# A change to a kernel

A Trainium2 kernel in raw Bass. Each change is traced through the code before it is run; then its result is given, and at the end why.

## The inputs

From the reference program:

~~~python
kernel_name = 'mk_seq_postln_d1_jaxref_r8_7f67aa'
~~~

The reference program's inputs, by name, type and shape:

~~~text
L0_attn_X: float32 [1, 1024, 256]
L0_attn_W_in: float32 [768, 256]
L0_attn_b_in: float32 [768]
L0_attn_W_out: float32 [256, 256]
L0_attn_b_out: float32 [256]
L0_ffn_gate_w: float32 [256, 8]
L0_ffn_fc1_w: float32 [8, 256, 256]
L0_ffn_fc1_b: float32 [8, 256]
L0_ffn_fc2_w: float32 [8, 256, 256]
L0_ffn_fc2_b: float32 [8, 256]
L0_ffn_alpha: float32 [8]
~~~

## The kernel

This version passes the check below. Parts that the changes do not touch are left out, as marked.

~~~python
from contextlib import ExitStack
import numpy as np
import concourse.bass as bass
from concourse import mybir
ALU = mybir.AluOpType
ACT = mybir.ActivationFunctionType
AX_X = mybir.AxisListType.X
F32 = mybir.dt.float32
F32R = mybir.dt.float32r
P = 128
ROPE_THETA = 10000.0
# ... lines 12 to 19 stand in the diff
    E = expert_w.shape[0]
    ROT = 2 * rope_tok.shape[-1]
    HALF = rope_tok.shape[-1]
    NH = S // 512
    TPH = T // NH
    assert (D, KD, NH, E, T) == (256, 2, 2, 8, 8)
    with ExitStack() as ctx:
        def sb(name, shape, dt=F32):
            return ctx.enter_context(nc.sbuf_tensor(name, shape, dt))
        def sem(name):
            return ctx.enter_context(nc.semaphore(name))
        ps = ctx.enter_context(nc.psum_tensor("ps", [P, 8, 512], F32))
        xT = sb("xT", [P, KD, S])
# ... lines 33 to 50 stand in the diff
        wkv_lo = sb("wkv_lo", [P, KD, 2 * D], F32R)
        wq_hi = sb("wq_hi", [P, KD, D + ROT], F32R)
        wq_lo = sb("wq_lo", [P, KD, D + ROT], F32R)
        kv = sb("kv", [P, T, 2 * D])
        ksq = sb("ksq", [P, T])
# ... lines 56 to 61 left out
        qa = sb("qa", [P, NH, 512])
        qb = sb("qb", [P, NH, 512])
        qT = sb("qT", [P, KD, S])
        gT_hi = sb("gT_hi", [P, KD, S], F32R)
        gT_lo = sb("gT_lo", [P, KD, S], F32R)
        z = sb("z", [P, T, D])
        acc = sb("acc", [P, T, D])
        x1 = sb("x1", [P, T, D])
        rot_a, rot_b = (x1[:, i * T // 2:(i + 1) * T // 2, :].rearrange("p t (u r) -> p (t u) r", r=ROT)
                        for i in range(2))
        stats = sb("stats", [P, T, 6])
# ... lines 73 to 78 stand in the diff
        gpad = sb("gpad", [P, KD, P], F32R)
        lgT = sb("lgT", [2 * E, S])
        lgp = sb("lgp", [P, T, 2 * E])
        lg = sb("lg", [P, T, E])
        lg2 = sb("lg2", [P, T, E])
# ... lines 84 to 86 left out
        which = sb("which", [P, 2, T])
# ... lines 88 to 90 left out
        comb = sb("comb", [P, T, E])
        comb_p = sb("comb_p", [P, T, 2 * E])
        combT = sb("combT", [2 * E, S], F32R)
        b2_hi = sb("b2_hi", [2 * E, D], F32R)
        b2_lo = sb("b2_lo", [2 * E, D], F32R)
# ... lines 96 to 141 stand in the diff
                for slot in range(2):
                    sp.wait_ge(w2_ok, pair * 2 + (slot - 1))
                    sp.dma_start(wraw[:, slot, :], expert_w[bass.ds(pair * 2 + slot, 1)].squeeze(0))\
                      .then_inc(l_exp[slot], 16)
            for j in range(T // 2):
                sp.wait_ge(out_ok, 2 * j + 2)
                sp.dma_start(out[2 * j * P:(2 * j + 2) * P, :].rearrange("(t p) d -> p t d", p=P),
                             z[:, 2 * j:2 * j + 2, :]).then_inc(stored, 16)
            sp.wait_ge(stored, 16 * (T // 2))
        @block.gpsimd
        def _(pool):
            g = nc.gpsimd
            g.memset(ident[:], 0.0).then_inc(ident0, 1)
            g.memset(zero[:], 0.0).then_inc(const_ok, 1)
            g.memset(eps[:], LN_EPS).then_inc(const_ok, 1)
            g.memset(raw(gpad[:]), 0.0).then_inc(gpad0, 1)
            pool.wait_ge(ident0, 1)
# ... lines 159 to 193 stand in the diff
                cols = slice(part * 2 * D, (part + 1) * 2 * D)
                src = wraw[:, slot, cols]
                g.tensor_tensor(w_hi[:, slot, cols], src, zero[:].to_broadcast([P, 2 * D]),
                                ALU.add).then_inc(w_part, 1)
                pool.wait_ge(w_part, n_parts)
                g.tensor_tensor(w_lo[:, slot, cols], src, raw(w_hi[:, slot, cols]), ALU.subtract).then_inc(ok, 1)
            pool.wait_ge(const_ok, 1)
            for e in range(2):
                pool.wait_ge(l_exp[e], 16)
                split(e, 0, 2 * e + 1, w1_ok)
                split(e, 1, 2 * e + 2, w2_ok)
            with pool.Fori(1, E // 2) as pair:
# ... lines 206 to 249 stand in the diff
                             bias=eps[:]).then_inc(sd_ok, 1)
            def x1_high(t):
                act.wait_ge(x1T_mm, t + 1)
# ... lines 253 to 277 stand in the diff
                a.copy(lgT[:, half(n)], ps[0:2 * E, 4 + n, :]).then_inc(lgT_ok, 1)
            gelu(0, 0, 1, b1[:, 0, :])
            gelu(0, 1, 0, b1[:, 0, :])
            act.wait_ge(lgp_mm, 1)
            a.copy(lgp[:], ps[:, 6, 0:T * 2 * E].rearrange("p (t c) -> p t c", t=T)).then_inc(lgp_ok, 1)
            gelu(0, 1, 1, b1[:, 0, :])
            act.wait_ge(gap_ok, 1)
            a.activation(th[:], gap[:], ACT.Tanh, scale=0.5).then_inc(th_ok, 1)
            for n in range(NH):
                for m in range(KD):
                    gelu(1, n, m, b1[:, 1, :])
            for c in range(2):
                act.wait_ge(combT_mm, c + 1)
                a.copy(combT[:, half(c)], ps[0:2 * E, 6 + c, :]).then_inc(combT_ok, 1)
            with act.Fori(1, E // 2) as pair:
                e0 = pair * 2
                a.copy(b1_now[:], b1[:, bass.ds(e0, 2), :]).then_inc(b1_ok, 1)
                act.wait_ge(b1_ok, pair)
                for slot in range(2):
                    for n in range(NH):
                        for m in range(KD):
                            gelu(e0 + slot, n, m, b1_now[:, slot, :])
            for j in range(T // 2):
# ... lines 301 to 319 stand in the diff
                dve.wait_ge(knorm_ok, n + 1)
# ... lines 321 to 348 stand in the diff
                                       in1=rT[:, 0, half(n)], op0=ALU.add, op1=ALU.mult).then_inc(qab_ok, 1)
# ... lines 350 to 362 stand in the diff
            dve.wait_ge(acol_ok, 1)
            for k in range(KD):
                v.tensor_scalar(wo_hi[:, k, :], wout[:, k, :], acol[:, k:k + 1], None,
                                ALU.mult).then_inc(wo_hi_ok, 1)
            for k in range(KD):
                dve.wait_ge(wo_hi_ok, k + 1)
# ... lines 369 to 396 stand in the diff
                                raw(fT_hi[:, :, tile(t)]), ALU.subtract).then_inc(x1_lo_ok, 1)
# ... lines 398 to 413 stand in the diff
                i = 2 * n + m
                dve.wait_ge(g_hi_ok, e * 4 + (i + 1))
                v.tensor_tensor(gT_lo[:, m, half(n)], h[:, i, :], raw(gT_hi[:, m, half(n)]),
                                ALU.subtract).then_inc(g_lo_ok, 1)
            def combine(e, n, first=False):
                for j in (2 * n, 2 * n + 1):
                    dve.wait_ge(y_mm, e * 4 + (j + 1))
                    if not first:
                        dve.wait_ge(y_ok, e * 4 + (j - 3))
                    for t in (2 * j, 2 * j + 1):
                        w = comb[:, t, e:e + 1] if isinstance(e, int) else comb[:, t, bass.ds(e, 1)]
                        last = v.scalar_tensor_tensor(
                            out=acc[:, t, :], in0=ps[:, 4 + j, (t % 2) * D:(t % 2 + 1) * D], scalar=w,
                            in1=(x1 if first else acc)[:, t, :], op0=ALU.mult, op1=ALU.add)
                    last.then_inc(y_ok, 1)
            g_low(0, 0, 0)
            g_low(0, 0, 1)
            g_low(0, 1, 0)
            steps = [0]
            def step(ins):
                steps[0] += 1
                ins.then_inc(route, 1)
# ... lines 436 to 442 stand in the diff
                step(v.reduce_max(top[:, k, :], src[:], axis=AX_X))
                step(v.tensor_tensor(hit[:], src[:], per_tile(top[:, k, :]), ALU.is_equal))
                step(v.tensor_tensor(hit[:], hit[:], order_b, ALU.mult))
                step(v.reduce_max(which[:, k, :], hit[:], axis=AX_X))
                step(v.tensor_tensor(sel[:, k, :, :], order_b, per_tile(which[:, k, :]), ALU.is_equal))
            largest(0, lg)
            step(v.scalar_tensor_tensor(out=lg2[:], in0=sel[:, 0, :, :], scalar=MASKED, in1=lg[:],
                                        op0=ALU.mult, op1=ALU.add))
            largest(1, lg2)
            v.tensor_tensor(gap[:], top[:, 0, :], top[:, 1, :], ALU.subtract).then_inc(gap_ok, 1)
            g_low(0, 1, 1)
            dve.wait_ge(th_ok, 1)
            v.tensor_scalar(wt[:, 0, :], th[:], 0.5, 0.5, ALU.mult, ALU.add)
            step(v.tensor_scalar(wt[:, 1, :], th[:], -0.5, 0.5, ALU.mult, ALU.add))
# ... lines 457 to 463 stand in the diff
            combine(0, 0, first=True)
            for m in range(KD):
                g_low(1, 0, m)
            combine(0, 1, first=True)
            for m in range(KD):
                g_low(1, 1, m)
            combine(1, 0)
            for i, j in enumerate((2, 3, 0, 1)):
                dve.wait_ge(bias_mm, i + 1)
                dve.wait_ge(y_ok, 4 + j + 1 if j < 2 else j + 1)
                for t in (2 * j, 2 * j + 1):
                    last = v.tensor_tensor(acc[:, t, :], ps[:, 4 + j, (t % 2) * D:(t % 2 + 1) * D],
                                           acc[:, t, :], ALU.add)
                last.then_inc(bias_ok, 1)
            dve.wait_ge(bias_ok, 4)
            with dve.Fori(1, E // 2) as pair:
                e0 = pair * 2
                for slot in range(2):
                    for m in range(KD):
                        g_low(e0 + slot, 0, m)
                    combine(e0 + (slot - 1), 1)
                    for m in range(KD):
                        g_low(e0 + slot, 1, m)
                    combine(e0 + slot, 0)
            def last_stats(j):
                dve.wait_ge(y_ok, 4 * (E - 1) + j + 1)
                for t in (2 * j, 2 * j + 1):
                    v.bn_stats(stats[:, t, :], acc[:, t, :]).then_inc(stats2_ok, 1)
# ... lines 492 to 514 stand in the diff
                for k, (lh, ll, rh, rl) in enumerate(terms):
                    nc.tensor.matmul(dst, lh, rh, start=k == 0, stop=False)
# ... lines 517 to 530 stand in the diff
                        pe.wait_ge(kv_ok, 4 + bank + 1)
                    product(ps[:, bank, :], [(wq_hi[:, k, tile(m)], wq_lo[:, k, tile(m)],
                                              fT_hi[:, k, half(n)], fT_lo[:, k, half(n)]) for k in range(KD)])\
                        .then_inc(q_mm, 1)
            pe.wait_ge(wq_lo_ok, 1)
            q_half(0)
            pe.wait_ge(kv_ok, T)
            for t in range(T):
                pe.wait_ge(kv_prod, t + 1)
                pe.wait_ge(krec_ok, t // TPH + 1)
                for k in range(KD):
                    last = nc.tensor.matmul(ps[:, 2 + k, 0:1], z[:, t, tile(k)], krec[:, t:t + 1],
                                            start=t == 0, stop=t == T - 1)
            last.then_inc(a_mm, 1)
# ... lines 545 to 551 stand in the diff
                    pe.wait_ge(z_ok, t - 3)
                product(ps[:, 4 + t % 4, 0:D], [(gT_hi[:, k, tile(t)], gT_lo[:, k, tile(t)],
                                                 wo_hi[:, k, :], wo_lo[:, k, :]) for k in range(KD)])\
                    .then_inc(o_mm, 1)
            def x1_transpose(t):
                pe.wait_ge(x1_ok, t + 1)
                if t >= 2:
                    pe.wait_ge(x1_lo_ok, t - 1)
                for k in range(KD):
                    last = nc.tensor.transpose(ps[:, 2 + t % 2, tile(k)], x1[:, t, tile(k)], ident[:])
                last.then_inc(x1T_mm, 1)
            def fc1(e, slot, n):
                for m in range(KD):
                    if not isinstance(e, int) or e > 0:
                        pe.wait_ge(h_ok, e * 4 + (2 * n + m - 3))
                    product(ps[:, 2 * n + m, :],
# ... lines 568 to 574 stand in the diff
                    if not isinstance(e, int) or e > 0:
                        pe.wait_ge(y_ok, e * 4 + (j - 3))
                    for t in (2 * j, 2 * j + 1):
                        last = product(ps[:, 4 + j, (t % 2) * D:(t % 2 + 1) * D],
                                       [(gT_hi[:, k, tile(t)], gT_lo[:, k, tile(t)],
# ... lines 580 to 593 stand in the diff
                for k in range(KD):
                    nc.tensor.matmul(ps[:, 4 + n, :], gpad[:, k, :], fT_hi[:, k, half(n)], start=k == 0, stop=False)
                    last = nc.tensor.matmul(ps[:, 4 + n, :], gpad[:, k, :], fT_lo[:, k, half(n)],
                                            start=False, stop=k == KD - 1)
                last.then_inc(lg_mm, 1)
            fc1(0, 0, 1)
            pe.wait_ge(lgT_ok, 2)
            for t in range(T):
                last = nc.tensor.transpose(ps[:, 6, t * 2 * E:(t + 1) * 2 * E], lgT[:, tile(t)],
                                           ident[0:2 * E, 0:2 * E])
# ... lines 604 to 611 stand in the diff
            pe.wait_ge(comb_p_ok, 1)
            pe.wait_ge(y_ok, 4)
            for t in range(T):
                last = nc.tensor.transpose(ps[0:2 * E, 6 + t // 4, tile(t % 4)], comb_p[:, t, :], ident[:])
                if t % 4 == 3:
                    last.then_inc(combT_mm, 1)
            pe.wait_ge(w2_ok, 2)
# ... lines 619 to 621 left out
            for j in (2, 3, 0, 1):
                if j < 2:
                    pe.wait_ge(y_ok, 4 + j + 1)
                for t in (2 * j, 2 * j + 1):
                    dst = ps[:, 4 + j, (t % 2) * D:(t % 2 + 1) * D]
                    nc.tensor.matmul(dst, combT[:, tile(t)], b2_hi[:], start=True, stop=False)
                    last = nc.tensor.matmul(dst, combT[:, tile(t)], b2_lo[:], start=False, stop=True)
                last.then_inc(bias_mm, 1)
            with pe.Fori(1, E // 2) as pair:
                e0 = pair * 2
                for slot in range(2):
                    pe.wait_ge(w1_ok, e0 + (slot + 1))
# ... lines 634 to 637 left out
                    pe.wait_ge(w2_ok, e0 + (slot + 1))
                    fc2(e0 + slot, slot, 0)
            fc2(E - 1, 1, 1)
def kernel(**inputs):
# ... lines 642 to 645 left out
    S, D = x.shape
    T, KD, ROT = S // P, D // P, D // 2
    def blocks(m):
        return m.reshape(-1, P, m.shape[-1]).transpose(1, 0, 2)
    w_in, b_in = a["attn_W_in"], a["attn_b_in"]
    swap = np.arange(ROT) ^ 1
    w_q = np.concatenate([w_in[:D], w_in[:ROT][swap]])
    b_q = np.concatenate([b_in[:D], b_in[:ROT][swap]]).reshape(-1, P).T
    inv_freq = (np.float32(1.0) / np.float32(ROPE_THETA) ** (np.arange(0, ROT, 2, dtype=np.float32)
                                                             / np.float32(ROT))).astype(np.float32)
    angle = np.arange(S, dtype=np.float32)[:, None] * inv_freq[None, :]
    cos, sin = np.cos(angle), np.sin(angle)
    rope_tok = np.stack([t.reshape(T, P, ROT // 2).transpose(1, 0, 2) for t in (cos, sin)], axis=1)
    sign = np.where(np.arange(ROT) % 2 == 0, -1.0, 1.0).astype(np.float32)
    rope_t = np.stack([np.repeat(cos, 2, axis=1).T, np.repeat(sin, 2, axis=1).T * sign[:, None]], axis=1)
# ... lines 661 to 683 stand in the diff
    for name, value in arrays.items():
        value = np.ascontiguousarray(value)
        send[f"in_{name}"] = value
        args.append(nc.dram_tensor(f"in_{name}", value.shape, F32, kind="ExternalInput").ap())
    out = nc.dram_tensor("out", (S, D), F32, kind="ExternalOutput")
    layer_kernel(nc, *args, out.ap())
    result = run_bass_kernel_spmd(nc, [send], core_ids=[0])
    return result.results[0]["out"].reshape(1, S, D)
~~~

## The check

Each version is built for the chip and then run in the instruction-level simulator with its race detector on. The run must end, and the outputs must be finite and agree with the reference within bounds. A version can fail by a data race, a semaphore race, a deadlock, NaN or inf, wrong values, a read of memory that it has not written, or a refusal by the build. The simulator fills memory that was never written with NaN and refuses most reads of bytes that still belong to an earlier tile.

## Change 1, to the kernel above

~~~diff
--- before.py
+++ after.py
@@ -12,8 +12,9 @@
 LN_EPS = 1e-5
 NORM_FLOOR = 1e-12
 MASKED = -3.0e38
-def layer_kernel(nc, x_tok, x_t, w_kv_t, w_q_t, w_out_t, b_kv, b_q, b_out, rope_tok, rope_t,
-                 gate_w, expert_w, fc1_b, fc2_b, alpha, tie_order, out):
+WARM_LOADS = 16
+def layer_kernel(nc, x_tok, x_t, w_kv_t, w_q_t, w_out_t, b_rows, rope_tok, rope_t,
+                 columns, expert_w, fc2_b, out):
     _, T, D = x_tok.shape
     S = T * P
     KD = D // P
@@ -33,18 +34,19 @@
         wkv = sb("wkv", [P, KD, 2 * D])
         wq = sb("wq", [P, KD, D + ROT])
         wout = sb("wout", [P, KD, D])
-        bkv = sb("bkv", [P, 2 * D])
-        bq = sb("bq", [P, 3])
-        bout = sb("bout", [P, D])
+        brow = sb("brow", [P, 3 * D])
+        bkv, bout = brow[:, 0:2 * D], brow[:, 2 * D:3 * D]
         rtok = sb("rtok", [P, 2, T, HALF])
         rT = sb("rT", [P, 2, S])
-        gw = sb("gw", [P, KD, E])
         wraw = sb("wraw", [P, 2, 4 * D])
-        b1 = sb("b1", [P, E, KD])
+        cols = sb("cols", [P, columns.shape[1]])
+        bq = cols[:, 0:3]
+        gw = cols[:, 3:3 + KD * E].rearrange("p (k e) -> p k e", k=KD)
+        b1 = cols[:, 3 + KD * E:3 + 2 * KD * E].rearrange("p (e k) -> p e k", k=KD)
+        alp = cols[:, 3 + 2 * KD * E:3 + 2 * KD * E + E]
+        order = cols[:, 3 + 2 * KD * E + E:3 + 2 * KD * E + 2 * E]
         b1_now = sb("b1_now", [P, 2, KD])
         b2 = sb("b2", [2 * E, D])
-        alp = sb("alp", [P, E])
-        order = sb("order", [P, E])
         fT_hi = sb("fT_hi", [P, KD, S], F32R)
         fT_lo = sb("fT_lo", [P, KD, S], F32R)
         wkv_hi = sb("wkv_hi", [P, KD, 2 * D], F32R)
@@ -73,6 +75,7 @@
         mv = sb("mv", [P, T, 2])
         sd = sb("sd", [P, T])
         rstd = sb("rstd", [P, T])
+        shift = sb("shift", [P, T])
         ident = sb("ident", [P, P])
         eps = sb("eps", [P, 1])
         zero = sb("zero", [P, 1])
@@ -96,46 +99,68 @@
         w_hi = sb("w_hi", [P, 2, 4 * D], F32R)
         w_lo = sb("w_lo", [P, 2, 4 * D], F32R)
         h = kv[:, 0:2 * NH, :]
-        l_wkv, l_wq, l_wout, l_bkv, l_bq, l_bout, l_rtok, l_rT, l_small, l_x = (
-            sem(f"l_{n}") for n in "wkv wq wout bkv bq bout rtok rT small x".split())
+        l_wq, l_wout, l_brow, l_rtok, l_rT, l_cols, l_b2, l_x = (
+            sem(f"l_{n}") for n in "wq wout brow rtok rT cols b2 x".split())
+        l_wkv = [sem(f"l_wkv{k}") for k in range(KD)]
         l_xT = [sem(f"l_xT{c}") for c in range(4)]
         l_exp = [sem(f"l_exp{slot}") for slot in range(2)]
         stored = sem("stored")
         wkv_hi_ok, wkv_lo_ok, xT_hi_ok, xT_lo_ok, wq_hi_ok, wq_lo_ok = (
             sem(n) for n in "wkv_hi_ok wkv_lo_ok xT_hi_ok xT_lo_ok wq_hi_ok wq_lo_ok".split())
-        kv_mm, kv_ok, rot_parts, rot_ok, kv_prod, ksq_ok, knorm_ok, kfloor_ok, krec_ok = (
-            sem(n) for n in "kv_mm kv_ok rot_parts rot_ok kv_prod ksq_ok knorm_ok kfloor_ok krec_ok".split())
+        kv_mm, kv_ok, rot_parts, rot_ok, vrot_parts, vrot_ok, kv_prod, ksq_ok, knorm_ok, kfloor_ok, krec_ok = (
+            sem(n) for n in "kv_mm kv_ok rot_parts rot_ok vrot_parts vrot_ok kv_prod ksq_ok knorm_ok kfloor_ok krec_ok".split())
         q_mm, qab_ok, q_rot_ok, q_pass_ok, q_hi_ok, q_lo_ok = (
             sem(n) for n in "q_mm qab_ok q_rot_ok q_pass_ok q_hi_ok q_lo_ok".split())
         a_mm, acol_ok, wo_hi_ok, wo_lo_ok = (sem(n) for n in "a_mm acol_ok wo_hi_ok wo_lo_ok".split())
-        o_mm, res_dbl, res_ok, z_ok, stats_ok, mv_ok, sd_ok, rstd_ok, x1_ok, x1T_mm, x1_hi_ok, x1_lo_ok = (
-            sem(n) for n in "o_mm res_dbl res_ok z_ok stats_ok mv_ok sd_ok rstd_ok x1_ok x1T_mm x1_hi_ok x1_lo_ok".split())
+        o_mm, res_dbl, res_ok, z_ok, stats_ok, mv_ok, sd_ok, rstd_ok, shift_ok, x1_ok, x1T_mm, x1_hi_ok, x1_lo_ok = (
+            sem(n) for n in "o_mm res_dbl res_ok z_ok stats_ok mv_ok sd_ok rstd_ok shift_ok x1_ok x1T_mm x1_hi_ok x1_lo_ok".split())
         ident0, ident_ok, gpad0, gate_hi_ok, gate_ok, b2_hi_ok, b2_ok = (
             sem(n) for n in "ident0 ident_ok gpad0 gate_hi_ok gate_ok b2_hi_ok b2_ok".split())
         lg_mm, lgT_ok, lgp_mm, lgp_ok, route, gap_ok, th_ok, comb_p_ok, combT_mm, combT_ok, bias_mm, bias_ok = (
             sem(n) for n in "lg_mm lgT_ok lgp_mm lgp_ok route gap_ok th_ok comb_p_ok combT_mm combT_ok bias_mm bias_ok".split())
-        const_ok, b1_ok, w_part, w1_ok, w2_ok, fc1_mm, h_ok, g_hi_ok, g_lo_ok, y_mm, y_ok = (
-            sem(n) for n in "const_ok b1_ok w_part w1_ok w2_ok fc1_mm h_ok g_hi_ok g_lo_ok y_mm y_ok".split())
-        stats2_ok, mv2_ok, sd2_ok, rstd2_ok, out_ok = (
-            sem(n) for n in "stats2_ok mv2_ok sd2_ok rstd2_ok out_ok".split())
+        const_ok, b1_ok, w_part, w1_ok, w2_ok, h_ok, g_hi_ok, g_lo_ok, y_mm, y_ok = (
+            sem(n) for n in "const_ok b1_ok w_part w1_ok w2_ok h_ok g_hi_ok g_lo_ok y_mm y_ok".split())
+        fc1_mm = [sem(f"fc1_mm{n}") for n in range(NH)]
+        stats2_ok, mv2_ok, sd2_ok, rstd2_ok, shift2_ok, out_ok = (
+            sem(n) for n in "stats2_ok mv2_ok sd2_ok rstd2_ok shift2_ok out_ok".split())
         def raw(part):
             return part.bitcast(F32)
         def half(n):
             return slice(n * 512, (n + 1) * 512)
         def tile(t):
             return slice(t * P, (t + 1) * P)
+        POOL_ROTATES = ((0, 2), (2, 3), (4, 6), (6, 7))
+        DVE_ROTATES = (3, 7)
+        def pairs(ap):
+            return ap.rearrange("p t (i c) -> p t i c", c=2)
+        def rotary_product(t0, t1, part, c):
+            tiles = slice(t0, t1)
+            return (pairs((rot_a, rot_b)[part][:, tiles, :])[:, :, :, c],
+                    pairs(kv[:, tiles, 0:ROT])[:, :, :, c if part == 0 else 1 - c], rtok[:, part, tiles, :])
+        def rotary_sum(t0, t1, c):
+            tiles = slice(t0, t1)
+            return (pairs(kv[:, tiles, 0:ROT])[:, :, :, c], pairs(rot_a[:, tiles, :])[:, :, :, c],
+                    pairs(rot_b[:, tiles, :])[:, :, :, c])
         block = ctx.enter_context(nc.Block())
         @block.sync
         def _(sp):
-            sp.dma_start(wkv[:], w_kv_t).then_inc(l_wkv, 16)
-            for c in range(4):
-                cols = slice(c * 256, (c + 1) * 256)
-                sp.dma_start(xT[:, :, cols], x_t[:, :, cols]).then_inc(l_xT[c], 16)
+            def load_x_t(c):
+                part = slice(c * 256, (c + 1) * 256)
+                sp.dma_start(xT[:, :, part], x_t[:, :, part]).then_inc(l_xT[c], 16)
+            sp.dma_start(wkv[:, 0, :], w_kv_t[:, 0, :]).then_inc(l_wkv[0], 16)
+            load_x_t(0)
+            sp.dma_start(wkv[:, 1, :], w_kv_t[:, 1, :]).then_inc(l_wkv[1], 16)
+            load_x_t(1)
+            sp.dma_start(brow[:], b_rows.partition_broadcast(P)).then_inc(l_brow, 16)
+            load_x_t(2)
+            load_x_t(3)
             sp.dma_start(rtok[:], rope_tok).then_inc(l_rtok, 16)
             sp.dma_start(wq[:], w_q_t).then_inc(l_wq, 16)
+            sp.dma_start(acc[:], x_tok).then_inc(l_x, 16)
+            sp.dma_start(cols[:], columns).then_inc(l_cols, 16)
             sp.dma_start(rT[:], rope_t).then_inc(l_rT, 16)
             sp.dma_start(wout[:], w_out_t).then_inc(l_wout, 16)
-            sp.dma_start(acc[:], x_tok).then_inc(l_x, 16)
+            sp.dma_start(b2[:], fc2_b).then_inc(l_b2, 16)
             for e in range(2):
                 sp.dma_start(wraw[:, e, :], expert_w[e]).then_inc(l_exp[e], 16)
             with sp.Fori(1, E // 2) as pair:
@@ -159,35 +184,28 @@
             g.affine_select(out=ident[:], in_=ident[:], compare_op=ALU.not_equal, fill=1.0, base=0,
                             pattern=[[-1, P]], channel_multiplier=1).then_inc(ident_ok, 1)
             pool.wait_ge(l_rtok, 16)
-            for j in range(T // 2):
-                two = slice(2 * j, 2 * j + 2)
-                k_pair = kv[:, two, 0:ROT].rearrange("p t (i c) -> p t i c", c=2)
-                a_pair = rot_a[:, two, :].rearrange("p t (i c) -> p t i c", c=2)
-                b_pair = rot_b[:, two, :].rearrange("p t (i c) -> p t i c", c=2)
-                pool.wait_ge(kv_ok, 2 * j + 2)
+            for i, (t0, t1) in enumerate(POOL_ROTATES):
+                pool.wait_ge(kv_ok, t1)
                 for c in range(2):
-                    g.tensor_tensor(a_pair[:, :, :, c], k_pair[:, :, :, c], rtok[:, 0, two, :], ALU.mult)
-                    g.tensor_tensor(b_pair[:, :, :, c], k_pair[:, :, :, 1 - c], rtok[:, 1, two, :],
-                                    ALU.mult).then_inc(rot_parts, 1)
-                pool.wait_ge(rot_parts, 2 * j + 2)
-                g.tensor_tensor(k_pair[:, :, :, 0], a_pair[:, :, :, 0], b_pair[:, :, :, 0], ALU.subtract)
-                g.tensor_tensor(k_pair[:, :, :, 1], a_pair[:, :, :, 1], b_pair[:, :, :, 1],
-                                ALU.add).then_inc(rot_ok, 1)
-            pool.wait_ge(l_x, 16)
-            g.tensor_tensor(acc[:], acc[:], acc[:], ALU.add).then_inc(res_dbl, 1)
-            pool.wait_ge(l_bout, 16)
-            pool.wait_ge(res_dbl, 1)
-            g.tensor_tensor(acc[:], acc[:], bout[:].unsqueeze(1).to_broadcast([P, T, D]),
-                            ALU.add).then_inc(res_ok, 1)
+                    g.tensor_tensor(*rotary_product(t0, t1, 0, c), ALU.mult)
+                    g.tensor_tensor(*rotary_product(t0, t1, 1, c), ALU.mult).then_inc(rot_parts, 1)
+                pool.wait_ge(rot_parts, 2 * i + 2)
+                pool.wait_ge(ksq_ok, t1)
+                g.tensor_tensor(*rotary_sum(t0, t1, 0), ALU.subtract)
+                g.tensor_tensor(*rotary_sum(t0, t1, 1), ALU.add).then_inc(rot_ok, 1)
+            pool.wait_ge(l_brow, 16)
             for n in range(NH):
-                pool.wait_ge(qab_ok, 2 * n + 2)
-                g.tensor_tensor(qT[:, 0, half(n)], qa[:, n, :], qb[:, n, :], ALU.add).then_inc(q_rot_ok, 1)
-            pool.wait_ge(l_small, 5 * 16)
+                pool.wait_ge(res_dbl, n + 1)
+                four = slice(n * TPH, (n + 1) * TPH)
+                g.tensor_tensor(acc[:, four, :], acc[:, four, :], bout.unsqueeze(1).to_broadcast([P, TPH, D]),
+                                ALU.add).then_inc(res_ok, 1)
+            pool.wait_ge(l_cols, 16)
             pool.wait_ge(gpad0, 1)
-            g.tensor_copy(gpad[:, :, 0:E], gw[:]).then_inc(gate_hi_ok, 1)
+            g.tensor_copy(gpad[:, :, 0:E], gw).then_inc(gate_hi_ok, 1)
+            pool.wait_ge(l_b2, 16)
             g.tensor_copy(b2_hi[:], b2[:]).then_inc(b2_hi_ok, 1)
             pool.wait_ge(gate_hi_ok, 1)
-            g.tensor_tensor(gpad[:, :, E:2 * E], gw[:], raw(gpad[:, :, 0:E]), ALU.subtract).then_inc(gate_ok, 1)
+            g.tensor_tensor(gpad[:, :, E:2 * E], gw, raw(gpad[:, :, 0:E]), ALU.subtract).then_inc(gate_ok, 1)
             pool.wait_ge(b2_hi_ok, 1)
             g.tensor_tensor(b2_lo[:], b2[:], raw(b2_hi[:]), ALU.subtract).then_inc(b2_ok, 1)
             def split(slot, part, n_parts, ok):
@@ -206,44 +224,47 @@
                 e0 = pair * 2
                 for slot in range(2):
                     pool.wait_ge(l_exp[slot], pair * 16 + 16)
-                    pool.wait_ge(fc1_mm, e0 * 4 + (4 * slot - 4))
+                    pool.wait_ge(fc1_mm[1], e0 * 2 + (2 * slot - 2))
                     split(slot, 0, e0 * 2 + (2 * slot + 1), w1_ok)
                     pool.wait_ge(y_mm, e0 * 4 + (4 * slot - 4))
                     split(slot, 1, e0 * 2 + (2 * slot + 2), w2_ok)
         @block.scalar
         def _(act):
             a = nc.scalar
-            act.dma_start(bkv[:], b_kv.partition_broadcast(P)).then_inc(l_bkv, 16)
-            act.dma_start(bq[:], b_q).then_inc(l_bq, 16)
-            act.dma_start(bout[:], b_out.partition_broadcast(P)).then_inc(l_bout, 16)
-            act.dma_start(gw[:], gate_w).then_inc(l_small, 16)
-            act.dma_start(b1[:], fc1_b).then_inc(l_small, 16)
-            act.dma_start(b2[:], fc2_b).then_inc(l_small, 16)
-            act.dma_start(alp[:], alpha.partition_broadcast(P)).then_inc(l_small, 16)
-            act.dma_start(order[:], tie_order.partition_broadcast(P)).then_inc(l_small, 16)
-            act.wait_ge(l_wkv, 16)
-            a.copy(wkv_hi[:], wkv[:]).then_inc(wkv_hi_ok, 1)
-            for c in range(4):
-                cols = slice(c * 256, (c + 1) * 256)
+            def x_high(c):
+                part = slice(c * 256, (c + 1) * 256)
                 act.wait_ge(l_xT[c], 16)
-                a.copy(fT_hi[:, :, cols], xT[:, :, cols]).then_inc(xT_hi_ok, 1)
+                a.copy(fT_hi[:, :, part], xT[:, :, part]).then_inc(xT_hi_ok, 1)
+            for k in range(KD):
+                act.wait_ge(l_wkv[k], 16)
+                a.copy(wkv_hi[:, k, :], wkv[:, k, :]).then_inc(wkv_hi_ok, 1)
+                x_high(k)
+            x_high(2)
+            x_high(3)
             act.wait_ge(l_wq, 16)
             a.copy(wq_hi[:], wq[:]).then_inc(wq_hi_ok, 1)
             for t in range(T):
-                act.wait_ge(rot_ok, t // 2 + 1)
-                a.activation(gT_lo[:, t // TPH, (t % TPH) * D:(t % TPH + 1) * D], kv[:, t, 0:D], ACT.Square, accum_out=ksq[:, t:t + 1]).then_inc(ksq_ok, 1)
+                act.wait_ge(kv_ok, t + 1)
+                a.activation(gT_lo[:, t // TPH, (t % TPH) * D:(t % TPH + 1) * D], kv[:, t, 0:D], ACT.Square,
+                             accum_out=ksq[:, t:t + 1]).then_inc(ksq_ok, 1)
                 if t % TPH == TPH - 1:
                     act.wait_ge(ksq_ok, t + 1)
                     q4 = slice(t - TPH + 1, t + 1)
                     a.activation(knorm[:, q4], ksq[:, q4], ACT.Sqrt).then_inc(knorm_ok, 1)
-            act.wait_ge(l_bq, 16)
+                if t in (3, 5):
+                    if t == 3:
+                        act.wait_ge(l_x, 16)
+                    four = slice((t - 3) // 2 * TPH, ((t - 3) // 2 + 1) * TPH)
+                    a.mul(acc[:, four, :], acc[:, four, :], 2.0).then_inc(res_dbl, 1)
+            act.wait_ge(l_cols, 16)
             for n in range(NH):
                 act.wait_ge(q_mm, 3 * n + 3)
                 a.activation(qT[:, 1, half(n)], ps[:, (6, 1)[n], :], ACT.Identity,
                              bias=bq[:, 1:2]).then_inc(q_pass_ok, 1)
+                act.wait_ge(q_rot_ok, n + 1)
+                a.copy(gT_hi[:, 0, half(n)], qT[:, 0, half(n)]).then_inc(q_hi_ok, 1)
                 act.wait_ge(q_pass_ok, n + 1)
-                act.wait_ge(q_rot_ok, n + 1)
-                a.copy(gT_hi[:, :, half(n)], qT[:, :, half(n)]).then_inc(q_hi_ok, 1)
+                a.copy(gT_hi[:, 1, half(n)], qT[:, 1, half(n)]).then_inc(q_hi_ok, 1)
             def root(j):
                 act.wait_ge(mv_ok, 2 * j + 2)
                 a.activation(sd[:, 2 * j:2 * j + 2], mv[:, 2 * j:2 * j + 2, 1], ACT.Sqrt,
@@ -253,25 +274,30 @@
                 a.copy(fT_hi[:, :, tile(t)], ps[:, 2 + t % 2, 0:D].rearrange("p (k c) -> p k c", k=KD))\
                  .then_inc(x1_hi_ok, 1)
             act.wait_ge(const_ok, 2)
+            def normalise(j, src, dst, shifts, done):
+                act.wait_ge(shifts, j + 1)
+                for t in (2 * j, 2 * j + 1):
+                    a.activation(dst[:, t, :], src[:, t, :], ACT.Identity, scale=rstd[:, t:t + 1],
+                                 bias=shift[:, t:t + 1]).then_inc(done, 1)
             root(0)
-            root(1)
-            x1_high(0)
-            x1_high(1)
-            root(2)
-            x1_high(2)
-            x1_high(3)
-            root(3)
-            for t in range(4, T):
-                x1_high(t)
+            normalise(0, z, x1, shift_ok, x1_ok)
+            for j in range(1, T // 2):
+                root(j)
+                x1_high(2 * j - 2)
+                x1_high(2 * j - 1)
+                normalise(j, z, x1, shift_ok, x1_ok)
+            x1_high(T - 2)
+            x1_high(T - 1)
             def gelu(e, n, m, bias):
                 i = 2 * n + m
-                act.wait_ge(fc1_mm, e * 4 + (i + 1))
+                act.wait_ge(fc1_mm[n], e * 2 + (m + 1))
                 if not isinstance(e, int) or e > 0:
                     act.wait_ge(g_lo_ok, e * 4 + (i - 3))
                 a.activation(h[:, i, :], ps[:, i, :], ACT.Gelu, bias=bias[:, m:m + 1]).then_inc(h_ok, 1)
                 act.wait_ge(h_ok, e * 4 + (i + 1))
+                if isinstance(e, int) and e == 1 and n == 0:
+                    act.wait_ge(y_mm, 2)
                 a.copy(gT_hi[:, m, half(n)], h[:, i, :]).then_inc(g_hi_ok, 1)
-            act.wait_ge(l_small, 5 * 16)
             gelu(0, 0, 0, b1[:, 0, :])
             for n in range(NH):
                 act.wait_ge(lg_mm, n + 1)
@@ -301,19 +327,36 @@
                 act.wait_ge(mv2_ok, 2 * j + 2)
                 a.activation(sd[:, 2 * j:2 * j + 2], mv[:, 2 * j:2 * j + 2, 1], ACT.Sqrt,
                              bias=eps[:]).then_inc(sd2_ok, 1)
+                normalise(j, acc, z, shift2_ok, out_ok)
         @block.vector
         def _(dve):
             v = nc.vector
+            def kv_low(k):
+                dve.wait_ge(wkv_hi_ok, k + 1)
+                v.tensor_tensor(wkv_lo[:, k, :], wkv[:, k, :], raw(wkv_hi[:, k, :]),
+                                ALU.subtract).then_inc(wkv_lo_ok, 1)
             def x_low(c):
-                cols = slice(c * 256, (c + 1) * 256)
+                part = slice(c * 256, (c + 1) * 256)
                 dve.wait_ge(xT_hi_ok, c + 1)
-                v.tensor_tensor(fT_lo[:, :, cols], xT[:, :, cols], raw(fT_hi[:, :, cols]),
+                v.tensor_tensor(fT_lo[:, :, part], xT[:, :, part], raw(fT_hi[:, :, part]),
                                 ALU.subtract).then_inc(xT_lo_ok, 1)
             def kv_out(t):
                 dve.wait_ge(kv_mm, t + 1)
-                v.tensor_tensor(kv[:, t, :], ps[:, t % 4, :], bkv[:], ALU.add).then_inc(kv_ok, 1)
+                v.tensor_tensor(kv[:, t, :], ps[:, t % 4, :], bkv, ALU.add).then_inc(kv_ok, 1)
+            def rotate(t):
+                i = DVE_ROTATES.index(t)
+                for c in range(2):
+                    v.tensor_tensor(*rotary_product(t, t + 1, 0, c), ALU.mult)
+                    v.tensor_tensor(*rotary_product(t, t + 1, 1, c), ALU.mult).then_inc(vrot_parts, 1)
+                dve.wait_ge(vrot_parts, 2 * i + 2)
+                dve.wait_ge(ksq_ok, t + 1)
+                v.tensor_tensor(*rotary_sum(t, t + 1, 0), ALU.subtract)
+                v.tensor_tensor(*rotary_sum(t, t + 1, 1), ALU.add).then_inc(vrot_ok, 1)
             def kv_product(t):
-                dve.wait_ge(rot_ok, t // 2 + 1)
+                if t in DVE_ROTATES:
+                    dve.wait_ge(vrot_ok, DVE_ROTATES.index(t) + 1)
+                else:
+                    dve.wait_ge(rot_ok, [t < t1 for _, t1 in POOL_ROTATES].index(True) + 1)
                 v.tensor_tensor(z[:, t, :], kv[:, t, 0:D], kv[:, t, D:2 * D], ALU.mult).then_inc(kv_prod, 1)
             def k_reciprocal(n):
                 q4 = slice(n * TPH, (n + 1) * TPH)
@@ -321,28 +364,34 @@
                 v.tensor_scalar(kfloor[:, q4], knorm[:, q4], NORM_FLOOR, None, ALU.max).then_inc(kfloor_ok, 1)
                 dve.wait_ge(kfloor_ok, n + 1)
                 v.reciprocal(krec[:, q4], kfloor[:, q4]).then_inc(krec_ok, 1)
-            dve.wait_ge(wkv_hi_ok, 1)
-            v.tensor_tensor(wkv_lo[:], wkv[:], raw(wkv_hi[:]), ALU.subtract).then_inc(wkv_lo_ok, 1)
+            kv_low(0)
             x_low(0)
+            kv_low(1)
             x_low(1)
-            dve.wait_ge(l_bkv, 16)
+            dve.wait_ge(l_brow, 16)
             kv_out(0)
             x_low(2)
             kv_out(1)
             x_low(3)
             kv_out(2)
+            kv_out(3)
+            dve.wait_ge(l_rtok, 16)
+            rotate(3)
+            kv_out(4)
             dve.wait_ge(wq_hi_ok, 1)
             v.tensor_tensor(wq_lo[:], wq[:], raw(wq_hi[:]), ALU.subtract).then_inc(wq_lo_ok, 1)
-            kv_out(3)
+            kv_product(0)
+            kv_out(5)
+            kv_product(1)
+            kv_product(2)
+            kv_out(6)
+            kv_product(3)
+            k_reciprocal(0)
+            kv_out(7)
+            rotate(7)
+            k_reciprocal(1)
             for t in range(4, T):
-                kv_out(t)
-                kv_product(t - 4)
-            kv_product(4)
-            kv_product(5)
-            k_reciprocal(0)
-            kv_product(6)
-            kv_product(7)
-            k_reciprocal(1)
+                kv_product(t)
             def q_rotate(n):
                 dve.wait_ge(q_mm, 3 * n + 1)
                 v.scalar_tensor_tensor(out=qa[:, n, :], in0=ps[:, (4, 7)[n], :], scalar=bq[:, 0:1],
@@ -350,13 +399,17 @@
                 dve.wait_ge(q_mm, 3 * n + 2)
                 v.scalar_tensor_tensor(out=qb[:, n, :], in0=ps[:, (5, 0)[n], :], scalar=bq[:, 2:3],
                                        in1=rT[:, 1, half(n)], op0=ALU.add, op1=ALU.mult).then_inc(qab_ok, 1)
+                dve.wait_ge(qab_ok, 2 * n + 2)
+                v.tensor_tensor(qT[:, 0, half(n)], qa[:, n, :], qb[:, n, :], ALU.add).then_inc(q_rot_ok, 1)
             def q_low(n):
-                dve.wait_ge(q_hi_ok, n + 1)
-                v.tensor_tensor(gT_lo[:, :, half(n)], qT[:, :, half(n)], raw(gT_hi[:, :, half(n)]),
-                                ALU.subtract).then_inc(q_lo_ok, 1)
-            dve.wait_ge(l_bq, 16)
+                for k in range(KD):
+                    dve.wait_ge(q_hi_ok, 2 * n + k + 1)
+                    v.tensor_tensor(gT_lo[:, k, half(n)], qT[:, k, half(n)], raw(gT_hi[:, k, half(n)]),
+                                    ALU.subtract).then_inc(q_lo_ok, 1)
+            dve.wait_ge(l_cols, 16)
             dve.wait_ge(l_rT, 16)
             q_rotate(0)
+            q_low(0)
             dve.wait_ge(a_mm, 1)
             v.tensor_copy(acol[:], ps[:, 2:4, 0]).then_inc(acol_ok, 1)
             dve.wait_ge(l_wout, 16)
@@ -369,28 +422,25 @@
                 v.scalar_tensor_tensor(out=wo_lo[:, k, :], in0=wout[:, k, :], scalar=acol[:, k:k + 1],
                                        in1=raw(wo_hi[:, k, :]), op0=ALU.mult,
                                        op1=ALU.subtract).then_inc(wo_lo_ok, 1)
-            q_low(0)
             q_rotate(1)
             q_low(1)
-            def norm_stats(t, got, done):
-                v.bn_stats(stats[:, t, :], z[:, t, :]).then_inc(got, 1)
-                dve.wait_ge(got, t + 1)
-                v.bn_aggr(mv[:, t, :], stats[:, t, :]).then_inc(done, 1)
             def first_sum(j):
                 for t in (2 * j, 2 * j + 1):
                     dve.wait_ge(o_mm, t + 1)
                     v.tensor_tensor(z[:, t, :], ps[:, 4 + t % 4, 0:D], acc[:, t, :], ALU.add).then_inc(z_ok, 1)
                 for t in (2 * j, 2 * j + 1):
                     dve.wait_ge(z_ok, t + 1)
-                    norm_stats(t, stats_ok, mv_ok)
-            def normalise(j, dst, roots, recs, done):
+                    v.bn_stats(stats[:, t, :], z[:, t, :]).then_inc(stats_ok, 1)
+                for t in (2 * j, 2 * j + 1):
+                    dve.wait_ge(stats_ok, t + 1)
+                    v.bn_aggr(mv[:, t, :], stats[:, t, :]).then_inc(mv_ok, 1)
+            def norm_scales(j, roots, recs, done):
                 two = slice(2 * j, 2 * j + 2)
                 dve.wait_ge(roots, j + 1)
                 v.reciprocal(rstd[:, two], sd[:, two]).then_inc(recs, 1)
                 dve.wait_ge(recs, j + 1)
-                for t in (2 * j, 2 * j + 1):
-                    v.tensor_scalar(dst[:, t, :], z[:, t, :], mv[:, t, 0:1], rstd[:, t:t + 1],
-                                    ALU.subtract, ALU.mult).then_inc(done, 1)
+                v.scalar_tensor_tensor(out=shift[:, two], in0=mv[:, two, 0], scalar=-1.0, in1=rstd[:, two],
+                                       op0=ALU.mult, op1=ALU.mult).then_inc(done, 1)
             def x1_low(t):
                 dve.wait_ge(x1_hi_ok, t + 1)
                 v.tensor_tensor(fT_lo[:, :, tile(t)], ps[:, 2 + t % 2, 0:D].rearrange("p (k c) -> p k c", k=KD),
@@ -398,16 +448,14 @@
             dve.wait_ge(res_ok, 1)
             first_sum(0)
             first_sum(1)
-            normalise(0, x1, sd_ok, rstd_ok, x1_ok)
-            first_sum(2)
-            normalise(1, x1, sd_ok, rstd_ok, x1_ok)
-            x1_low(0)
-            x1_low(1)
-            first_sum(3)
-            normalise(2, x1, sd_ok, rstd_ok, x1_ok)
-            x1_low(2)
-            x1_low(3)
-            normalise(3, x1, sd_ok, rstd_ok, x1_ok)
+            norm_scales(0, sd_ok, rstd_ok, shift_ok)
+            dve.wait_ge(res_ok, 2)
+            for j in range(2, T // 2):
+                first_sum(j)
+                norm_scales(j - 1, sd_ok, rstd_ok, shift_ok)
+                x1_low(2 * j - 4)
+                x1_low(2 * j - 3)
+            norm_scales(T // 2 - 1, sd_ok, rstd_ok, shift_ok)
             for t in range(4, T):
                 x1_low(t)
             def g_low(e, n, m):
@@ -436,7 +484,7 @@
                 dve.wait_ge(route, steps[0])
             def per_tile(ap):
                 return ap.unsqueeze(2).to_broadcast([P, T, E])
-            order_b = order[:].unsqueeze(1).to_broadcast([P, T, E])
+            order_b = order.unsqueeze(1).to_broadcast([P, T, E])
             dve.wait_ge(lgp_ok, 1)
             step(v.tensor_tensor(lg[:], lgp[:, :, 0:E], lgp[:, :, E:2 * E], ALU.add))
             def largest(k, src):
@@ -457,7 +505,7 @@
             v.tensor_tensor(hit[:], sel[:, 0, :, :], per_tile(wt[:, 0, :]), ALU.mult)
             step(v.tensor_tensor(lg2[:], sel[:, 1, :, :], per_tile(wt[:, 1, :]), ALU.mult))
             step(v.tensor_tensor(lg[:], hit[:], lg2[:], ALU.add))
-            step(v.tensor_tensor(comb[:], lg[:], alp[:].unsqueeze(1).to_broadcast([P, T, E]), ALU.mult))
+            step(v.tensor_tensor(comb[:], lg[:], alp.unsqueeze(1).to_broadcast([P, T, E]), ALU.mult))
             step(v.tensor_copy(comb_p[:, :, 0:E].bitcast(F32R), comb[:]))
             v.tensor_tensor(comb_p[:, :, E:2 * E], comb[:], comb_p[:, :, 0:E], ALU.subtract)\
              .then_inc(comb_p_ok, 1)
@@ -492,23 +540,15 @@
                 for t in (2 * j, 2 * j + 1):
                     dve.wait_ge(stats2_ok, t + 1)
                     v.bn_aggr(mv[:, t, :], stats[:, t, :]).then_inc(mv2_ok, 1)
-            def last_norm(j):
-                two = slice(2 * j, 2 * j + 2)
-                dve.wait_ge(sd2_ok, j + 1)
-                v.reciprocal(rstd[:, two], sd[:, two]).then_inc(rstd2_ok, 1)
-                dve.wait_ge(rstd2_ok, j + 1)
-                for t in (2 * j, 2 * j + 1):
-                    v.tensor_scalar(z[:, t, :], acc[:, t, :], mv[:, t, 0:1], rstd[:, t:t + 1],
-                                    ALU.subtract, ALU.mult).then_inc(out_ok, 1)
             last_stats(0)
             last_stats(1)
-            last_norm(0)
-            last_norm(1)
+            norm_scales(0, sd2_ok, rstd2_ok, shift2_ok)
+            norm_scales(1, sd2_ok, rstd2_ok, shift2_ok)
             combine(E - 1, 1)
             last_stats(2)
             last_stats(3)
-            last_norm(2)
-            last_norm(3)
+            norm_scales(2, sd2_ok, rstd2_ok, shift2_ok)
+            norm_scales(3, sd2_ok, rstd2_ok, shift2_ok)
         @block.tensor
         def _(pe):
             def product(dst, terms):
@@ -517,14 +557,23 @@
                     nc.tensor.matmul(dst, lh, rl, start=False, stop=False)
                     last = nc.tensor.matmul(dst, ll, rh, start=False, stop=k == len(terms) - 1)
                 return last
-            pe.wait_ge(wkv_lo_ok, 1)
+            def stay_warm(n):
+                for _ in range(n):
+                    nc.tensor.matmul(ps[:, 7, 0:P], ident[:], ident[:], start=True, stop=True)
+            pe.wait_ge(ident_ok, 1)
+            stay_warm(WARM_LOADS)
             for t in range(T):
                 pe.wait_ge(xT_lo_ok, t // 2 + 1)
                 if t >= 4:
                     pe.wait_ge(kv_ok, t - 3)
-                product(ps[:, t % 4, :], [(fT_hi[:, k, tile(t)], fT_lo[:, k, tile(t)],
-                                           wkv_hi[:, k, :], wkv_lo[:, k, :]) for k in range(KD)])\
-                    .then_inc(kv_mm, 1)
+                for k in range(KD):
+                    if t == 0:
+                        pe.wait_ge(wkv_lo_ok, k + 1)
+                    f_hi, f_lo = fT_hi[:, k, tile(t)], fT_lo[:, k, tile(t)]
+                    nc.tensor.matmul(ps[:, t % 4, :], f_hi, wkv_hi[:, k, :], start=k == 0, stop=False)
+                    nc.tensor.matmul(ps[:, t % 4, :], f_hi, wkv_lo[:, k, :], start=False, stop=False)
+                    last = nc.tensor.matmul(ps[:, t % 4, :], f_lo, wkv_hi[:, k, :], start=False, stop=k == KD - 1)
+                last.then_inc(kv_mm, 1)
             def q_half(n):
                 for m, bank in zip((0, 2, 1), ((4, 5, 6), (7, 0, 1))[n]):
                     if bank < 4:
@@ -545,7 +594,7 @@
             q_half(1)
             pe.wait_ge(wo_lo_ok, KD)
             for t in range(T):
-                pe.wait_ge(q_lo_ok, t // TPH + 1)
+                pe.wait_ge(q_lo_ok, KD * (t // TPH + 1))
                 if t == 3:
                     pe.wait_ge(qab_ok, 3)
                 if t >= 4:
@@ -568,7 +617,7 @@
                             [(w_hi[:, slot, k * D + m * P:k * D + (m + 1) * P],
                               w_lo[:, slot, k * D + m * P:k * D + (m + 1) * P],
                               fT_hi[:, k, half(n)], fT_lo[:, k, half(n)]) for k in range(KD)])\
-                        .then_inc(fc1_mm, 1)
+                        .then_inc(fc1_mm[n], 1)
             def fc2(e, slot, n):
                 pe.wait_ge(g_lo_ok, e * 4 + (2 * n + 2))
                 for j in (2 * n, 2 * n + 1):
@@ -580,14 +629,17 @@
                                          w_hi[:, slot, (2 + k) * D:(3 + k) * D],
                                          w_lo[:, slot, (2 + k) * D:(3 + k) * D]) for k in range(KD)])
                     last.then_inc(y_mm, 1)
-            pe.wait_ge(ident_ok, 1)
             for t in range(4):
                 x1_transpose(t)
             pe.wait_ge(w1_ok, 1)
             pe.wait_ge(x1_lo_ok, 4)
             fc1(0, 0, 0)
-            for t in range(4, T):
-                x1_transpose(t)
+            x1_transpose(4)
+            x1_transpose(5)
+            pe.wait_ge(w1_ok, 2)
+            fc1(1, 1, 0)
+            x1_transpose(6)
+            x1_transpose(7)
             pe.wait_ge(gate_ok, 1)
             pe.wait_ge(x1_lo_ok, T)
             for n in range(NH):
@@ -604,8 +656,6 @@
             last.then_inc(lgp_mm, 1)
             pe.wait_ge(w2_ok, 1)
             fc2(0, 0, 0)
-            pe.wait_ge(w1_ok, 2)
-            fc1(1, 1, 0)
             pe.wait_ge(lgp_ok, 1)
             fc2(0, 0, 1)
             fc1(1, 1, 1)
@@ -661,23 +711,25 @@
     E = a["ffn_gate_w"].shape[1]
     experts = np.concatenate([a["ffn_fc1_w"].reshape(E, KD, P, D), a["ffn_fc2_w"].reshape(E, KD, P, D)],
                              axis=1).transpose(0, 2, 1, 3).reshape(E, P, 4 * D)
+    columns = np.concatenate([
+        b_q,
+        blocks(a["ffn_gate_w"]).reshape(P, -1),
+        a["ffn_fc1_b"].reshape(E, KD, P).transpose(2, 0, 1).reshape(P, -1),
+        np.broadcast_to(a["ffn_alpha"], (P, E)),
+        np.broadcast_to(np.arange(E, 0, -1, dtype=np.float32), (P, E)),
+    ], axis=1)
     arrays = {
         "x_tok": x.reshape(T, P, D).transpose(1, 0, 2),
         "x_t": blocks(x.T),
         "w_kv_t": blocks(w_in[D:].T),
         "w_q_t": blocks(w_q.T),
         "w_out_t": blocks(a["attn_W_out"].T),
-        "b_kv": b_in[D:],
-        "b_q": b_q,
-        "b_out": a["attn_b_out"],
+        "b_rows": np.concatenate([b_in[D:], a["attn_b_out"]]),
         "rope_tok": rope_tok,
         "rope_t": rope_t,
-        "gate_w": blocks(a["ffn_gate_w"]),
+        "columns": columns,
         "expert_w": experts,
-        "fc1_b": a["ffn_fc1_b"].reshape(E, KD, P).transpose(2, 0, 1),
         "fc2_b": np.concatenate([a["ffn_fc2_b"]] * 2),
-        "alpha": a["ffn_alpha"],
-        "tie_order": np.arange(E, 0, -1).astype(np.float32),
     }
     nc = bacc.Bacc("TRN2", target_bir_lowering=False, num_devices=1)
     send, args = {}, []
~~~

### Trace

1. Hunks in order.
- Signature: new `WARM_LOADS`; inputs merged into `b_rows` and `columns`.
- Buffers: `brow` gives `bkv` and `bout`; `cols` gives `bq`, `gw`, `b1`, `alp` and `order`; `shift` is new.
- Semaphores: `l_wkv[k]`, `l_brow`, `l_cols`, `l_b2`, `vrot_*`, `shift_ok`, `shift2_ok`, `fc1_mm[n]`.
- SP: all loads move here, in a new order.
- Pool: rotates tiles 0-1, 2, 4-5, 6; bias add to `acc` in two halves; the q sum is removed.
- Pool loop: waits `fc1_mm[1]`.
- ACT: split by k; squares before the rotary; doubles `acc`; per-k `q_hi_ok`; `normalise` into `x1` and `z`; `gelu` waits `fc1_mm[n]`.
- DVE: rotates tiles 3 and 7, makes the q sum, `norm_scales`, new order.
- PE: 16 warm matmuls into bank 7; KV matmuls per k; `fc1(1, 1, 0)` moved between `x1_transpose(5)` and `x1_transpose(6)`.
- Host: packs `columns` and `b_rows`.

2. Packed columns. The widths are 3 for `b_q`, KD*E = 16 for the gate, 16 for fc1 bias, 8 and 8, total 51. The slices are 0:3, 3:19, 19:35, 35:43, 43:51. The host order is the same, and fc1 bias is flattened (e, k), matching `"p (e k) -> p e k"`. `b_rows` is 512 + 256 = 768 = 3*D. These agree. The name `cols` is reassigned only inside `split`; the SP, ACT and DVE users now say `part`, so `cols[:]` in SP finds the tensor.

3. Warm matmuls. Do they read unwritten bytes? `pe.wait_ge(ident_ok, 1)` precedes them, and Pool raises `ident_ok` at the finished identity. Bank 7 is next written by `q_half(1)` on PE itself, whose writes land in issue order by the Trainium skill's PSUM page, and that group starts afresh. Closed.

4. Early KV. PE at t=0 waits `xT_lo_ok` 1, then `wkv_lo_ok` 1 and 2. DVE makes kv_low(0), x_low(0), kv_low(1), x_low(1); ACT makes high 0, x 0, high 1, x 1 in step with that. `kv_out(0)` waits `l_brow` 16. No cycle.

5. Rotary in place. Can the square read half-rotated data? Pool waits `ksq_ok` t1 before its sums and DVE waits `ksq_ok` t + 1; the square waits only `kv_ok`. A rotation keeps the sum of squares, so the norm is the same. Pool's scratch tiles 0-1, 2, 4-5, 6 and DVE's 3, 7 are disjoint. `kv_product` maps tile 0,1 to `rot_ok` 1, 2 to 2, 4,5 to 3, 6 to 4, and 3,7 to `vrot_ok` 1, 2. DVE's `rotate(3)` follows `kv_out(3)`, so ACT's fourth square can finish. Products made on DVE are waited by `vrot_parts` 2 and 4.

6. Residual. ACT waits `l_x` before the first doubling, Pool waits `res_dbl` n + 1, and DVE waits `res_ok` 1 for tiles 0-3 and 2 for tiles 4-7. Closed in both halves.

7. Q path. ACT copies k=0 after `q_rot_ok`, k=1 after `q_pass_ok`; DVE `q_low` waits 2n + 1 and 2n + 2; PE waits 2 for t<4 and 4 afterwards. `q_low(0)` needs q_mm 3, which `q_half(0)` gives without `a_mm`. It moves.

8. First norm. DVE does first_sum 0, 1, norm_scales(0); ACT does root(0), normalise(0), root(1), x1_high(0), x1_high(1), normalise(1). `shift` reads `rstd` after `rstd_ok`, and ACT waits `shift_ok`. DVE j=2: first_sum(2) needs o_mm 6, PE's tile 5 needs z_ok 2, present. norm_scales(1) needs sd_ok 2, given by root(1), which needs mv_ok 4. x1_low(0), x1_low(1) follow. j=3: first_sum(3), norm_scales(2), x1_low(2), x1_low(3), so `x1_lo_ok` reaches 4. ACT's x1_high(2), x1_high(3) have PE's transposes 2 and 3. PE passes `x1_lo_ok` 4 and issues `fc1(0, 0, 0)`, then x1_transpose(4), (5): they need x1_ok 5 and 6, from normalise(2), which ACT reaches. So progress holds up to this point.

9. The moved `fc1(1, 1, 0)`. What does it wait on? `pe.wait_ge(w1_ok, 2)`: Pool's second `split(e, 0, ...)` gives it, with no dependence on PE beyond its KV matmuls. Inside `fc1`, e=1 > 0, so `pe.wait_ge(h_ok, e * 4 + (2 * n + m - 3))`: for m=0 that is 4 - 3 = 1, for m=1 it is 2. Who increments `h_ok`? Only `gelu` on ACT, and the first call is `gelu(0, 0, 0, b1[:, 0, :])`.

10. Where is that call in ACT's program? After the loop over j ending with normalise(3), then `x1_high(T - 2)` and `x1_high(T - 1)`. x1_high(6) begins with `act.wait_ge(x1T_mm, t + 1)`, i.e. 7. `x1T_mm` is incremented by `x1_transpose` alone. PE has issued transposes 0 to 5, so the value is 6. The seventh is `x1_transpose(6)`, which stands after `fc1(1, 1, 0)` in PE's program. PE waits `h_ok` >= 1 with `h_ok` = 0; ACT waits `x1T_mm` >= 7 with 6. Neither DVE nor Pool increments either one. The cycle is closed on every schedule.

11. Would m=0 passing help? No: m=1 needs `h_ok` 2 from `gelu(0, 0, 1, ...)`, which ACT places after `act.wait_ge(lg_mm, n + 1)`, and `lg_mm` comes from gate matmuls after `x1_transpose(7)`. A second cycle of the same kind. Before the change the call stood after `fc2(0, 0, 0)`, behind both the transposes and the gate matmuls, which is why its waits could be met.

12. Remaining places, briefly. The ACT wait `y_mm` 2 in `gelu` for e=1, n=0 guards `gT_hi` tiles of the first half against `fc2(0, 0, 0)`, which is sensible but is not reached. `fc1_mm[1]` in the Pool loop for pair 1, slot 0 waits 2, i.e. expert 0's second half; slot 1 waits 4. These counts fit. The last norm writes `z` on ACT with `out_ok`, two per j, and SP waits 2j + 2. Operand kinds are ordinary: `a.mul` on SBUF, Identity with `[P, 1]` scale and bias, and scalar_tensor_tensor with an immediate; nothing suggests a refusal.

13. Weighing. No unordered access was found in the portion before the stall, and the shapes and names resolve. The stall between PE at `h_ok` >= 1 and ACT at `x1T_mm` >= 7 is independent of timing. The left-out lines do not hold another increment of these two that could precede, as far as the printed order of PE and ACT shows. The forecast is a deadlock in the run.

Verdict before the run: it deadlocks (chance of passing: 2 in 100).

### Result

The version failed with a data race.

~~~text
RaceCondition: Single-core race (core 0)
READ(kv) without proper synchronization with prior op WRITE(kv) which is DVE instruction #10, but this READ is only synchronized with DVE instructions through #4.
Prior Instruction I-509 : DVE TensorTensor wait:S[kv_mm]>=4 out=[dt.float32@kv_set+1536:[[4096, 128], [1, 512]]] in=[dt.float32@ps_set+1536:[[4096, 128], [1, 512]], dt.float32@brow_set:[[768, 128], [1, 512]]] op=AluOpType.add  update:S[kv_ok]++1
Current Instruction I-511 : DVE TensorTensor wait:S[l_rtok]>=16 out=[dt.float32@x1_set+384:[[2048, 128], [2, 64]]] in=[dt.float32@kv_set+1536:[[4096, 128], [2, 64]], dt.float32@rtok_set+192:[[1024, 128], [1, 64]]] op=AluOpType.mult 
~~~

## Trying a fix

The read is `rotate(3)`'s first product, I-511: `kv` offset 1536 is tile 3, `rtok` 192 is 3*64. Its `l_rtok` wait orders only the load. The prior write, I-509, is `kv_out(3)`, DVE #10 counted from `kv_low(0)`. Its `kv_mm` 4 wait reaches PE, which waited `xT_lo_ok` 2, from #4; nothing waits on #10. The change moved this rotation from Pool, which waits `kv_ok`, to DVE without that wait. `rotate` must supply `kv_ok` t + 1 before its products, curing tile 7 too. Steps 9 to 11 name a separate deadlock, mended here as well: `fc1(1, 1, 0)` needs `h_ok` 1 and 2, so it must follow the transposes and gate matmuls. After `lgp_mm` it still precedes `fc2(0, 0, 0)`, as the new `y_mm` guard expects.

~~~diff
--- before.py
+++ after.py
@@ -346,4 +346,5 @@
             def rotate(t):
                 i = DVE_ROTATES.index(t)
+                dve.wait_ge(kv_ok, t + 1)
                 for c in range(2):
                     v.tensor_tensor(*rotary_product(t, t + 1, 0, c), ALU.mult)
@@ -637,6 +638,4 @@
             x1_transpose(4)
             x1_transpose(5)
-            pe.wait_ge(w1_ok, 2)
-            fc1(1, 1, 0)
             x1_transpose(6)
             x1_transpose(7)
@@ -655,4 +654,6 @@
                                            ident[0:2 * E, 0:2 * E])
             last.then_inc(lgp_mm, 1)
+            pe.wait_ge(w1_ok, 2)
+            fc1(1, 1, 0)
             pe.wait_ge(w2_ok, 1)
             fc2(0, 0, 0)
~~~

`kv_ok` reaches 4 and 8 from DVE writes already issued, so the new wait orders the products without a cycle. At its new place `fc1(1, 1, 0)` gets `h_ok` 2 from ACT after the `lgT` copies, and Pool's `w1_ok` 2 needs nothing from PE beyond its KV matmuls. Expert 1's `gT_hi` writes wait for `y_mm` 2, so `fc2(0, 0, 0)` keeps its operands. The risk is a further race hidden behind the first; none was found in the printed lines. Chance of passing: 84 in 100.

The patched version passed the check.

The run confirms that both faults are gone; it proves neither hunk alone, and the patched version was not run on a chip. The patch cures them, but gives up `fc1(1, 1, 0)` ahead of `x1_transpose(6)`. "must follow the transposes" holds only for ACT's printed order: both `gelu(0, 0, ...)` calls could precede `x1_high(T - 2)` instead. "nothing waits on #10" is false: ACT's `act.wait_ge(kv_ok, t + 1)` does. "Expert 1's `gT_hi` writes wait for `y_mm` 2" holds only for its first half, by `n == 0`; that is the half which `fc2(0, 0, 0)` reads.

## Why change 1 failed

The deciding rule comes from the message: DVE program order does not order a read after a write. The Trainium skill's VectorE page agrees that DRAIN does not make this safe. Before the change Pool made these products behind its own `kv_ok` wait.

Chip harm is unclear. That page measured stale values in the last columns just written, or in a one-column statistic. Here columns 0 to 127 of a 512-column write are read.

The trace in hindsight. Step 5 is the error. It checked scratch tiles, `ksq_ok`, `vrot_parts` and the `kv_product` waits, but never asked what orders `rotary_product(t, t + 1, 0, c)` on DVE after `kv_out(t)`. The contrast was printed: Pool has `pool.wait_ge(kv_ok, t1)` before its products, while DVE's `rotate` begins with none, and its `ksq_ok` wait comes only after them. Step 13's "No unordered access was found" fails with it.

The deadlock of steps 9 to 11 holds by the printed waits, but it lies later than the race, so ranking it first was wrong. No run shows it in isolation. The patched version lacks it: `fc1(1, 1, 0)` now stands behind the transposes and the gate matmuls, so ACT can raise `h_ok` to 2.

To carry over. When work moves from Pool to DVE, check that the wait on its input moves too, or that another wait covers that write, even where DVE itself wrote that input just before. After finding a late deadlock, still check every earlier same-engine read after write, since a race there is reported first.
